# A change to a kernel

A Trainium2 kernel in Tile for eight cores. Each change is traced through the code before it is run; then its result is given, and at the end why.

## The inputs

From the reference program:

~~~python
kernel_name = 'mk_decoder_postln_d1_seqx_r8_5964ca'
~~~

The reference program's inputs, by name, type and shape, before any split over the cores:

~~~text
x: bfloat16 [4, 256, 512]
ctx_4096: bfloat16 [4, 1601, 512]
L0_attn_Wq: bfloat16 [512, 16, 32]
L0_attn_bq: bfloat16 [16, 32]
L0_attn_Wk: bfloat16 [512, 16, 8]
L0_attn_bk: bfloat16 [16, 8]
L0_attn_Wv: bfloat16 [512, 16, 8]
L0_attn_bv: bfloat16 [16, 8]
L0_xattn_Wq: bfloat16 [512, 4096]
L0_xattn_Wk: bfloat16 [512, 1024]
L0_xattn_Wv: bfloat16 [512, 1024]
L0_xattn_Wo: bfloat16 [4096, 512]
L0_xattn_q_norm_w: bfloat16 [128]
L0_xattn_k_norm_w: bfloat16 [128]
L0_ffn_router_weight: bfloat16 [64, 512]
L0_ffn_router_bias: bfloat16 [64]
L0_ffn_expert_bias: bfloat16 [64, 512]
~~~

## The kernel

This version passes the check below. Parts that the changes do not touch are left out, as marked.

~~~python
import concourse.bass as bass
import concourse.tile as tile
from concourse import mybir
from concourse.masks import make_identity
F32 = mybir.dt.float32
BF = mybir.dt.bfloat16
ALU = mybir.AluOpType
ACTF = mybir.ActivationFunctionType
AX = mybir.AxisListType
B, S, E = 4, 256, 512
NCTX = 1601
NKV = NCTX + S
HD = 128
NH = 4
G = 4
KT_START = [i * 128 for i in range(13)] + [NCTX, NCTX + 128]
KT_SIZE = [128] * 12 + [65, 128, 128]
NKT = 15
LN_EPS = 1e-5
RMS_EPS = 1e-6
def input_shard_spec():
    bat = ("core_a", "core_b")
    return {
        "x": (bat, "hbm", None),
        "ctx_4096": (bat, None, None),
        "L0_xattn_Wq": (None, "hbm"),
        "L0_xattn_Wk": (None, "hbm"),
        "L0_xattn_Wv": (None, "hbm"),
        "L0_xattn_Wo": ("hbm", None),
    }
def kernel(tc, ins, outs):
# ... lines 32 to 37 left out
    with es:
        cst = es.enter_context(tc.sbuf_pool(name="cst", bufs=1))
        big = es.enter_context(tc.sbuf_pool(name="big", bufs=1))
        wk = es.enter_context(tc.sbuf_pool(name="wk", bufs=2))
        pp = es.enter_context(tc.sbuf_pool(name="pp", bufs=6))
        ps = es.enter_context(tc.psum_pool(name="ps", bufs=1))
        def psS():
            return ps.tile([128, 2, 512], F32, name="psS", tag="S", bufs=2)
        def psO(t, dt=F32):
            return ps.tile([128, 512], dt, name=f"psO{t}", tag=f"O{t}", bufs=1)
        def psM(shape, dt=F32):
            return ps.tile(shape, dt, name="psM", tag="M", bufs=2)
        nc.scalar.preload_act_table_set("natural_log_exp_and_others")
        ident = cst.tile([128, 128], BF, name="ident")
        make_identity(nc, ident[:])
        ones_m = cst.tile([128, 128], BF, name="ones_m")
        nc.gpsimd.memset(ones_m[:], 1.0 / 128.0)
        ones_1 = cst.tile([128, 128], BF, name="ones_1")
        nc.gpsimd.memset(ones_1[:], 1.0)
        onec = cst.tile([128, 1], BF, name="onec")
# ... lines 58 to 60 left out
        x_nat = big.tile([128, E], BF, name="x_nat")
        swq = big.tile([128, 4, 16, 32], BF, name="swq")
        swk = big.tile([128, 4, 16, 8], BF, name="swk")
        swv = big.tile([128, 4, 16, 8], BF, name="swv")
        wk_sb = big.tile([128, 4, 512], BF, name="wk_sb")
        wv_sb = big.tile([128, 4, 512], BF, name="wv_sb")
        kvT = [big.tile([128, 4, 512], BF, name=f"kvT{g}") for g in range(3)]
        ctx12 = big.tile([128, E], BF, name="ctx12")
        def load_T(g):
            for c in range(4):
                nc.sync.dma_start(out=kvT[g][:, c, :], in_=ctx_d[g * 512:(g + 1) * 512, c * 128:(c + 1) * 128], transpose=True)
        ctx0 = big.tile([128, 4, E], BF, name="ctx0")
        for i in range(2):
            nc.sync.dma_start(out=ctx0[:, 2 * i:2 * i + 2, :], in_=ctx_d[i * 256:i * 256 + 256, :].rearrange("(t p) e -> p t e", p=128))
        for hp in range(2):
# ... lines 76 to 83 left out
        bq_bc = cst.tile([128, 128, 4], BF, name="bq_bc")
        nc.gpsimd.dma_start(out=bq_bc[:], in_=ins["L0_attn_bq"][:].rearrange("d (h g) -> (d h) g", g=4).partition_broadcast(128))
        bk_bc = cst.tile([128, 128], BF, name="bk_bc")
        nc.gpsimd.dma_start(out=bk_bc[:], in_=ins["L0_attn_bk"][:].rearrange("d h -> (d h)").partition_broadcast(128))
        bv_bc = cst.tile([128, 16, 8], BF, name="bv_bc")
# ... lines 89 to 91 left out
        qnw = cst.tile([128, 2], BF, name="qnw")
        nc.gpsimd.dma_start(out=qnw[:, 0:1], in_=ins["L0_xattn_q_norm_w"][:].rearrange("(p o) -> p o", o=1))
        nc.gpsimd.dma_start(out=qnw[:, 1:2], in_=ins["L0_xattn_k_norm_w"][:].rearrange("(p o) -> p o", o=1))
        rb_bc = cst.tile([128, 64], BF, name="rb_bc")
        nc.gpsimd.dma_start(out=rb_bc[:], in_=ins["L0_ffn_router_bias"][:].partition_broadcast(128))
        rw_nat = cst.tile([64, 512], BF, name="rw_nat")
        nc.gpsimd.dma_start(out=rw_nat[:], in_=ins["L0_ffn_router_weight"][:])
        eb_sb = cst.tile([64, 512], BF, name="eb_sb")
        nc.gpsimd.dma_start(out=eb_sb[:], in_=ins["L0_ffn_expert_bias"][:])
        wq_sb = big.tile([128, 4, 2048], BF, name="wq_sb")
# ... lines 102 to 104 left out
        wo_sb = big.tile([128, 16, 512], BF, name="wo_sb")
# ... lines 106 to 108 left out
        nw = cst.tile([128, 1], F32, name="nw")
        nc.vector.tensor_tensor(out=nw[:], in0=qnw[:, 0:1], in1=qnw[:, 1:2], op=ALU.mult)
        epsc = {}
        for nm_, v_ in (("ln", LN_EPS), ("rms", RMS_EPS), ("rms128", 128 * RMS_EPS)):
            e_ = cst.tile([128, 1], F32, name="eps_" + nm_)
            nc.gpsimd.memset(e_[:], v_)
            epsc[nm_] = e_
        def rsqrt(o, i, eps, p=128, scale=1.0):
            nc.scalar.activation(o, i, ACTF.Ln, bias=epsc[eps][:p], scale=scale)
            nc.scalar.activation(o, o, ACTF.Exp, scale=-0.5)
        def layernorm(dst, src, p):
            st = wk.tile([128, 6], F32, name="ln_st")
            nc.vector.bn_stats(st[:p], src)
            mv = wk.tile([128, 2], F32, name="ln_mv")
            nc.vector.bn_aggr(mv[:p], st[:p])
            rs = wk.tile([128, 1], F32, name="ln_rs")
            rsqrt(rs[:p], mv[:p, 1:2], "ln", p)
            for d in dst:
                nc.vector.tensor_scalar(out=d, in0=src, scalar1=mv[:p, 0:1], scalar2=rs[:p], op0=ALU.subtract, op1=ALU.mult)
        qkvb = cst.tile([128, 384], F32, name="qkvb")
        x1 = big.tile([128, E], F32, name="x1")
        kv12 = big.tile([128, 4, 65], BF, name="kv12")
        xl = [big.tile([128, 4, 128], BF, name=f"xl{t}") for t in range(2)]
        kT = big.tile([128, NH, NKV], BF, name="kT")
        v_sb = big.tile([128, NKT, 512], BF, name="v_sb")
        rk = big.tile([128, NH, NKT], F32, name="rk")
        kss = big.tile([128, NKT, NH], F32, name="kss")
        nc.vector.memset(kss[:, 12, :], 1.0)
        def selfattn(st_ev):
            pq = psO(0)
            for c in range(4):
                lhs = xT[:, c, :]
                for g in range(4):
                    nc.tensor.matmul(pq[:, 0:128], lhsT=lhs, rhs=swq[:, c, :, :].rearrange("p d (h g) -> p d h g", g=4)[:, :, :, g],
                                     start=(c == 0 and g == 0), stop=(c == 3 and g == 3))
            for c in range(4):
                lhs = xT[:, c, :]
                nc.tensor.matmul(pq[:, 128:256], lhsT=lhs, rhs=swk[:, c], start=(c == 0), stop=(c == 3))
            for c in range(4):
                lhs = xT[:, c, :]
                nc.tensor.matmul(pq[:, 256:384], lhsT=lhs, rhs=swv[:, c].rearrange("p e h -> p h e"), start=(c == 0), stop=(c == 3))
            with tc.issue_after(st_ev.ins):
                nc.vector.tensor_reduce(qkvb[:, 0:128], bq_bc[:], axis=AX.X, op=ALU.add)
                nc.vector.tensor_copy(qkvb[:, 128:256], bk_bc[:])
                nc.vector.tensor_copy(qkvb[:, 256:384].rearrange("p (h e) -> p e h", h=8), bv_bc[:])
            qkv = wk.tile([128, 384], BF, name="qkv")
            nc.vector.tensor_tensor(out=qkv[:], in0=pq[:, 0:384], in1=qkvb[:], op=ALU.add)
            q3 = qkv[:, 0:128].rearrange("p (d h) -> p d h", h=8)
            k3 = qkv[:, 128:256].rearrange("p (d h) -> p d h", h=8)
            v3 = qkv[:, 256:384].rearrange("p (h e) -> p h e", e=16)
            pr = wk.tile([128, 16, 16, 8], BF, name="pr", bufs=1)
            nc.vector.tensor_tensor(out=pr[:], in0=q3.unsqueeze(2).to_broadcast([128, 16, 16, 8]),
                                    in1=k3.unsqueeze(1).to_broadcast([128, 16, 16, 8]), op=ALU.mult)
            sc = wk.tile([128, 16, 16], F32, name="sc")
            nc.vector.tensor_reduce(sc[:].rearrange("p d e -> p (d e)"), pr[:].rearrange("p d e h -> p (d e) h"), axis=AX.X, op=ALU.add)
            mx = wk.tile([128, 16], F32, name="mx")
            nc.vector.tensor_reduce(mx[:], sc[:], axis=AX.X, op=ALU.max)
            nc.vector.tensor_tensor(out=sc[:], in0=sc[:], in1=mx[:].unsqueeze(2).to_broadcast([128, 16, 16]), op=ALU.subtract)
            at = wk.tile([128, 16, 16], BF, name="at")
            nc.scalar.activation(at[:], sc[:], ACTF.Exp, scale=0.25)
            sm = wk.tile([128, 16], F32, name="sm")
            nc.vector.tensor_reduce(sm[:], at[:], axis=AX.X, op=ALU.add)
            nc.vector.reciprocal(sm[:], sm[:])
            pr2 = wk.tile([128, 16, 8, 16], BF, name="pr", bufs=1)
            nc.vector.tensor_tensor(out=pr2[:], in0=at[:].unsqueeze(2).to_broadcast([128, 16, 8, 16]),
                                    in1=v3.unsqueeze(1).to_broadcast([128, 16, 8, 16]), op=ALU.mult)
            o = wk.tile([128, 16, 8], F32, name="o")
            nc.vector.tensor_reduce(o[:].rearrange("p d h -> p (d h)"), pr2[:].rearrange("p d h e -> p (d h) e"), axis=AX.X, op=ALU.add)
            nc.vector.tensor_tensor(out=o[:], in0=o[:], in1=sm[:].unsqueeze(2).to_broadcast([128, 16, 8]), op=ALU.mult)
            y = wk.tile([128, E], F32, name="y")
            nc.vector.tensor_tensor(out=y[:].rearrange("p (a g) -> p a g", g=4), in0=x_nat[:].rearrange("p (a g) -> p a g", g=4),
                                    in1=o[:].rearrange("p d h -> p (d h)").unsqueeze(2).to_broadcast([128, 128, 4]), op=ALU.add)
            layernorm([x1b[:], x1[:]], y[:], 128)
        x1b = big.tile([128, E], BF, name="x1b")
        def x1_transposes():
            pt = psM([128, 4, 128], BF)
            for c in range(4):
                nc.tensor.transpose(pt[:, c, :], x1b[:, c * 128:(c + 1) * 128], ident[:])
            nc.scalar.copy(xl[1][:], pt[:])
            pair_send(0, xl[0], xl[1][:])
        rwT = cst.tile([128, 4, 64], BF, name="rwT")
        def kv_src(kt):
            if kt < 12:
                return lambda c: kvT[kt // 4][:, c, (kt % 4) * 128:(kt % 4 + 1) * 128]
            if kt == 12:
                return lambda c: kv12[:, c, :]
            return lambda c: xl[14 - kt][:, c, :]
        def ctx12_T():
            pt = psM([128, 4, 128], BF)
            for c in range(4):
                nc.tensor.transpose(pt[:, c, :65], ctx12[:65, c * 128:(c + 1) * 128], ident[:65, :65])
            nc.scalar.copy(kv12[:], pt[:, :, :65])
        k2s = {}
        def k_proj(kts, g=None):
            lo = KT_START[kts[0]]
            n = sum(KT_SIZE[kt] for kt in kts)
            for hp in range(2):
                pk = psS()
                for j in range(2):
                    h = 2 * hp + j
                    srcs = [(0, n, lambda c: kvT[g][:, c, :])] if g is not None else \
                        [(KT_START[kt] - lo, KT_SIZE[kt], kv_src(kt)) for kt in kts]
                    for o0, sz, f in srcs:
                        for c in range(4):
                            nc.tensor.matmul(pk[:, j, o0:o0 + sz], lhsT=wk_sb[:, c, h * 128:(h + 1) * 128], rhs=f(c), start=(c == 0), stop=(c == 3))
                nc.scalar.copy(kT[:, 2 * hp:2 * hp + 2, lo:lo + n], pk[:, :, :n])
                k2 = pp.tile([128, 2, 512], BF, name="k2", bufs=4)
                nc.gpsimd.tensor_tensor(out=k2[:, :, :n], in0=kT[:, 2 * hp:2 * hp + 2, lo:lo + n], in1=kT[:, 2 * hp:2 * hp + 2, lo:lo + n], op=ALU.mult)
                k2s[kts[0], hp] = k2
        def k_ss(kts):
            lo = KT_START[kts[0]]
            pss = psM([128, 4, NH])
            for j, kt in enumerate(kts):
                o0 = KT_START[kt] - lo
                sz = KT_SIZE[kt]
                for h in range(NH):
                    nc.tensor.matmul(pss[:sz, j, h:h + 1], lhsT=k2s[kts[0], h // 2][:, h % 2, o0:o0 + sz], rhs=onec[:], start=True, stop=True)
            js = list(range(len(kts)))
            if KT_SIZE[kts[0]] < 128:
                nc.vector.tensor_copy(kss[:65, kts[0], :], pss[:65, 0, :])
                js = js[1:]
            nc.vector.tensor_copy(kss[:, kts[js[0]]:kts[js[-1]] + 1, :], pss[:, js[0]:js[-1] + 1, :])
        def v_proj(kts):
            pv = psS()
            for j, kt in enumerate(kts):
                sz = KT_SIZE[kt]
                f = kv_src(kt)
                for c in range(4):
                    nc.tensor.matmul(pv[:sz, j, :], lhsT=f(c), rhs=wv_sb[:, c, :], start=(c == 0), stop=(c == 3))
            sz = KT_SIZE[kts[0]]
            nc.scalar.copy(v_sb[:sz, kts[0]:kts[0] + len(kts), :], pv[:sz, 0:len(kts), :])
        def rk_calc(lo, hi):
            rsqrt(rk[:, :, lo:hi].rearrange("p h k -> p k h"), kss[:, lo:hi, :], "rms128")
        def pair_send(si, dst, src):
            for arm in tc.SwitchCoreId([mybir.EngineType.Pool]):
                peer = arm.logical ^ 1
                ph = logical_to_physical_core_id(peer % TRN2_NUM_CORES_PER_NODE, arm.node_id_4, trn_type="TRN2")
                pa = PhysicalAddress.from_phys(ph)
                mask = get_dma_mask_from_physical(arm.pa.phys, ph)
                cc.remote_dma(dst[:], src, remote_sem=cc.sems[si], pid=pa.pnc, routing_id=arm.pa.rid, dma_engine_mask=mask)
            cc.wait_inc(cc.sems[si], 16, acquire=[dst[:]])
        xT = big.tile([128, 4, 128], BF, name="xT")
        warm = psO(1)
        for _ in range(20):
            nc.tensor.matmul(warm[:, 0:128], lhsT=ones_1[:], rhs=ones_1[:], start=True, stop=True)
        for i in range(4):
            if i % 2 == 0:
                pt = psM([128, 4, 128], BF)[:]
            else:
                pt = psO(i // 2, BF)[:].rearrange("p (c n) -> p c n", c=4)
            for c in range(4):
                nc.tensor.transpose(pt[:, c, :], ctx0[:, i, c * 128:(c + 1) * 128], ident[:])
            st_ev = (nc.scalar.copy, nc.vector.tensor_copy)[i % 2](kvT[0][:, :, i * 128:(i + 1) * 128], pt)
        k_proj([0, 1, 2, 3], 0)
        pt = psM([128, 4, 128], BF)
        for c in range(4):
            nc.tensor.transpose(pt[:, c, :], x_nat[:, c * 128:(c + 1) * 128], ident[:])
        nc.vector.tensor_copy(xT[:], pt[:])
        v_proj([0, 1])
        selfattn(st_ev)
        v_proj([2, 3])
        ctx12_T()
        k_proj([4, 5, 6, 7], 1)
        k_ss([0, 1, 2, 3])
        v_proj([4, 5])
        v_proj([6, 7])
        gath = big.tile([128, 8, E], BF, name="gath")
        nc.gpsimd.memset(gath[:], 0.0)
        x3 = gath[:, 0, :]
        send = big.tile([128, E], BF, name="send")
        recv = big.tile([128, E], BF, name="recv")
        fl_all = big.tile([128, 8, 16], F32, name="fl_all")
        cc_stack = ExitStack()
        cc = cc_stack.enter_context(tc.collective(replica_groups=[list(range(8))], sems=4,
                                                  shared_outs=[xl[0][:], recv[:], gath[:, 1:8, :], fl_all[:]]))
# ... lines 284 to 288 left out
        qT = big.tile([128, NH, 2, 512], BF, name="qT")
        q_st = {}
        def q_part(h, t, g):
# ... lines 292 to 297 left out
            if g == 3:
                qn = pp.tile([128, 512], BF, name="qn", bufs=5)
                nc.vector.tensor_copy(qn[:], pq[:].rearrange("p g n -> p (g n)"))
                q2 = pp.tile([128, 512], BF, name="q2", bufs=4)
                nc.vector.tensor_tensor(out=q2[:], in0=qn[:], in1=qn[:], op=ALU.mult)
                q_st[h, t] = (qn, q2)
        def q_proj(h, t):
            for g in range(4):
                q_part(h, t, g)
        def q_norm(h, t, late=False):
            qn, q2 = q_st[h, t]
            pn = psM([128, 512]) if late else psO(t)
            nc.tensor.matmul(pn[:], lhsT=ones_m[:], rhs=q2[:], start=True, stop=True)
            rq = pp.tile([128, 512], F32, name="rq", tag="rr", bufs=3)
            rsqrt(rq[:], pn[:], "rms")
            nc.vector.scalar_tensor_tensor(out=qT[:, h, t, :], in0=qn[:], scalar=nw[:, 0:1], in1=rq[:], op0=ALU.mult, op1=ALU.mult)
        pt = psM([128, 4, 64], BF)
        for c in range(4):
            nc.tensor.transpose(pt[:, c, :], rw_nat[:, c * 128:(c + 1) * 128], ident[:64, :64])
        nc.vector.tensor_copy(rwT[:], pt[:])
        q_proj(0, 1)
        q_proj(1, 1)
        k_proj([12, 13])
        q_norm(0, 1)
        q_proj(2, 1)
        v_proj([12])
        v_proj([13])
        q_norm(1, 1)
        q_proj(3, 1)
        k_ss([8, 9, 10, 11])
        rk_calc(0, 12)
        q_norm(2, 1)
        q_proj(0, 0)
        q_norm(3, 1)
        k_proj([14])
        k_ss([12, 13])
        q_proj(1, 0)
        q_norm(0, 0)
        v_proj([14])
        q_proj(2, 0)
        q_norm(1, 0)
        k_ss([14])
        rk_calc(12, 15)
        q_proj(3, 0)
        pn_ = psM([128, 64])
        for c in range(4):
            nc.tensor.matmul(pn_[:], lhsT=ones_1[:], rhs=rwT[:, c, :], start=(c == 0), stop=(c == 3))
        nsrw = cst.tile([128, 64], F32, name="nsrw")
        nc.vector.tensor_scalar(out=nsrw[:], in0=pn_[:], scalar1=-1.0, scalar2=None, op0=ALU.mult)
        wacc = big.tile([128, 2, E], F32, name="wacc")
        passes = [(0, (0, 1)), (1, (0, 1)), (2, (0, 1)), (3, (0,)), (3, (1,))]
        items = [(p, kt) for p in range(len(passes)) for kt in range(NKT)]
        st_ = {}
        def emit_S(i):
            p, kt = items[i]
            h, ts = passes[p]
            sz, st = KT_SIZE[kt], KT_START[kt]
            s_ps = psS()
            for j, t in enumerate(ts):
                nc.tensor.matmul(s_ps[:sz, j, :], lhsT=kT[:, h, st:st + sz], rhs=qT[:, h, t, :], start=True, stop=True)
            pt_ = pp.tile([128, 2, 512], BF, name="p", bufs=4)
            n = len(ts)
            nc.scalar.activation(pt_[:sz, :n, :], s_ps[:sz, :n, :], ACTF.Exp, scale=rk[:sz, h, kt:kt + 1])
            st_[i] = pt_
            if kt == 1:
                acc = pp.tile([128, 2, 512], BF, name="acc", bufs=2)
                st_["acc", p] = acc
                nc.vector.tensor_tensor(out=acc[:, :n], in0=st_[i - 1][:, :n], in1=pt_[:, :n], op=ALU.add)
            elif kt > 1 and i != len(items) - 1:
                acc = st_["acc", p]
                nc.vector.tensor_tensor(out=acc[:sz, :n], in0=acc[:sz, :n], in1=pt_[:sz, :n], op=ALU.add)
        def emit_PV(i):
            p, kt = items[i]
            h, ts = passes[p]
            sz = KT_SIZE[kt]
            if kt == 0:
                for t in ts:
                    st_["O", p, t] = psO(t)
            for j, t in enumerate(ts):
                nc.tensor.matmul(st_["O", p, t][:], lhsT=v_sb[:sz, kt, h * 128:(h + 1) * 128], rhs=st_[i][:sz, j, :], start=(kt == 0), stop=(kt == NKT - 1))
        def evac_O(p):
            for t in passes[p][1]:
                oU = pp.tile([128, 512], BF, name="oU", bufs=2)
                nc.vector.tensor_copy(oU[:], st_["O", p, t][:])
                st_["oU", p, t] = oU
        def sums(p):
            for j, t in enumerate(passes[p][1]):
                pz = psM([128, 4])
                for g in range(4):
                    nc.tensor.matmul(pz[:, g:g + 1], lhsT=st_["acc", p][:, j, g * 128:(g + 1) * 128], rhs=onec[:], start=True, stop=True)
                nc.vector.reciprocal(rsum[:, h_of(p, t)], pz[:])
                dg = pp.tile([128, 4, 128], BF, name="dg", bufs=2)
                nc.gpsimd.tensor_tensor(out=dg[:], in0=ident[:].unsqueeze(1).to_broadcast([128, 4, 128]),
                                        in1=rsum[:, h_of(p, t)].unsqueeze(2).to_broadcast([128, 4, 128]), op=ALU.mult)
                st_["dg", p, t] = dg
        def norm(p):
            for j, t in enumerate(passes[p][1]):
                pb = psM([128, 512])
                nc.tensor.matmul(pb[:], lhsT=ones_1[:], rhs=st_["dg", p, t][:].rearrange("p g n -> p (g n)"), start=True, stop=True)
                oT = pp.tile([128, 512], BF, name="oT", bufs=3)
                nc.vector.tensor_tensor(out=oT[:], in0=st_["oU", p, t][:], in1=pb[:], op=ALU.mult)
                st_["oT", p, t] = oT
        rsum = big.tile([128, 8, 4], F32, name="rsum")
        def h_of(p, t):
            return passes[p][0] * 2 + t
        def final_norm(p, t):
            pz = psM([128, 512])
            nc.tensor.matmul(pz[:], lhsT=ones_1[:], rhs=st_["acc", p][:, 0, :], start=True, stop=False)
            nc.tensor.matmul(pz[:], lhsT=ones_1[:], rhs=st_[len(items) - 1][:, 0, :], start=False, stop=True)
            rz = pp.tile([128, 512], F32, name="rz", tag="rr", bufs=3)
            oT = pp.tile([128, 512], BF, name="oT", bufs=3)
            for k in range(2):
                nc.scalar.activation(rz[:, k * 256:k * 256 + 256], pz[:, k * 256:k * 256 + 256], ACTF.Ln)
            for k in range(2):
                nc.scalar.activation(rz[:, k * 256:k * 256 + 256], rz[:, k * 256:k * 256 + 256], ACTF.Exp, scale=-1.0)
            for k in range(2):
                nc.vector.tensor_tensor(out=oT[:, k * 256:k * 256 + 256], in0=st_["O", p, t][:, k * 256:k * 256 + 256], in1=rz[:, k * 256:k * 256 + 256], op=ALU.mult)
            st_["oT", p, t] = oT
        def wo(p, t):
            h, ts = passes[p]
            pw = psM([128, E])
            for g in range(4):
                nc.tensor.matmul(pw[:], lhsT=st_["oT", p, t][:, g * 128:(g + 1) * 128], rhs=wo_sb[:, h * 4 + g, :], start=(g == 0), stop=(g == 3))
            if h == 0:
                if t == 1:
                    nc.vector.tensor_tensor(out=wacc[:, t, :], in0=pw[:], in1=x1[:], op=ALU.add)
                else:
                    nc.vector.tensor_copy(wacc[:, t, :], pw[:])
            elif h < NH - 1:
                nc.vector.tensor_tensor(out=wacc[:, t, :], in0=pw[:], in1=wacc[:, t, :], op=ALU.add)
            return pw
        def tail(pw, x3):
            yb = wk.tile([128, 2, 256], BF, name="yb", bufs=1)
            st = wk.tile([128, 2, 6], F32, name="st2")
            nc.vector.bn_stats(st[:, 0, :], pw[0][:, 0:256])
            nc.scalar.copy(yb[:, 0, :], pw[0][:, 0:256])
            nc.scalar.copy(yb[:, 1, :], pw[1][:, 0:256])
            nc.vector.bn_stats(st[:, 1, :], pw[1][:, 0:256])
            mv = wk.tile([128, 2], F32, name="ln_mv")
            nc.vector.bn_aggr(mv[:], st[:])
            pt = psM([128, 4, 128], BF)
            for c in range(4):
                nc.tensor.transpose(pt[:, c, :], yb[:, c // 2, (c % 2) * 128:(c % 2) * 128 + 128], ident[:])
            yT = wk.tile([128, 4, 128], BF, name="yT", bufs=1)
            nc.vector.tensor_copy(yT[:], pt[:])
            rs = wk.tile([128, 1], F32, name="ln_rs")
# ... lines 444 to 447 left out
            lg = wk.tile([128, 64], F32, name="lg")
            nc.vector.scalar_tensor_tensor(out=lg[:], in0=nsrw[:], scalar=mv[:, 0:1], in1=pl[:, 0:64], op0=ALU.mult, op1=ALU.add)
            nc.vector.scalar_tensor_tensor(out=lg[:], in0=lg[:], scalar=rs[:], in1=rb_bc[:], op0=ALU.mult, op1=ALU.add)
            t8 = wk.tile([128, 8], F32, name="t8")
            nc.vector.max(t8[:], lg[:])
            nm = wk.tile([128, 1], F32, name="nm")
            nc.vector.tensor_scalar(out=nm[:], in0=t8[:, 0:1], scalar1=-1.0, scalar2=None, op0=ALU.mult)
            lr = wk.tile([128, 64], F32, name="lr")
            nc.vector.match_replace(lr[:], t8[:], lg[:], -3.3e38)
            ea = wk.tile([128, 64], F32, name="ea")
            z = wk.tile([128, 1], F32, name="z")
            nc.scalar.activation(ea[:], lg[:], ACTF.Exp, bias=nm[:], accum_out=z[:])
            w = wk.tile([128, 64], BF, name="w")
            ws = wk.tile([128, 1], F32, name="ws")
            nc.vector.scalar_tensor_tensor(out=w[:], in0=lr[:], scalar=-3e38, in1=ea[:], op0=ALU.is_le, op1=ALU.mult, accum_out=ws[:])
            d = wk.tile([128, 1], F32, name="d")
            nc.vector.tensor_scalar(out=d[:], in0=ws[:], scalar1=z[:], scalar2=rs[:], op0=ALU.add, op1=ALU.mult)
            dm = wk.tile([128, 128], BF, name="dm")
# ... lines 466 to 468 left out
            wT = wk.tile([64, 128], BF, name="wT")
            nc.vector.tensor_copy(wT[:], pwt[:])
            rz = wk.tile([128, 1], F32, name="rz1")
            nc.vector.reciprocal(rz[:], z[:])
            rz2 = wk.tile([128, 1], F32, name="rz2")
            nc.vector.tensor_scalar(out=rz2[:], in0=rz[:], scalar1=rz[:], scalar2=None, op0=ALU.mult)
            lrz = wk.tile([128, 1], F32, name="lrz")
            nc.scalar.activation(lrz[:], rz[:], ACTF.Ln)
            pb = (psS(), psS())
            for k in range(2):
                nc.tensor.matmul(pb[k][:, 0, 0:256], lhsT=dm[:], rhs=yb[:, k, :], start=True, stop=False)
            for k in range(2):
                nc.tensor.matmul(pb[k][:, 0, 0:256], lhsT=wT[:], rhs=eb_sb[:, k * 256:k * 256 + 256], start=False, stop=True)
            st3 = wk.tile([128, 2, 6], F32, name="st2")
            for k in range(2):
                nc.vector.bn_stats(st3[:, k, :], pb[k][:, 0, 0:256])
            mv3 = wk.tile([128, 2], F32, name="ln_mv")
            nc.vector.bn_aggr(mv3[:], st3[:])
            rs3 = wk.tile([128, 1], F32, name="ln_rs")
            nc.scalar.activation(rs3[:], mv3[:, 1:2], ACTF.Ln, bias=epsc["ln"][:], scale=rz2[:])
            nc.scalar.activation(rs3[:], rs3[:], ACTF.Exp, scale=-0.5, bias=lrz[:])
            nb = wk.tile([128, 1], F32, name="nb")
            nc.vector.tensor_scalar(out=nb[:], in0=mv3[:, 0:1], scalar1=rs3[:], scalar2=-1.0, op0=ALU.mult, op1=ALU.mult)
            nc.vector.tensor_scalar(out=x3[:, 0:256], in0=pb[0][:, 0, 0:256], scalar1=mv3[:, 0:1], scalar2=rs3[:], op0=ALU.subtract, op1=ALU.mult)
            nc.scalar.activation(x3[:, 256:512], pb[1][:, 0, 0:256], ACTF.Identity, scale=rs3[:], bias=nb[:])
        def true_max_path():
            mt = big.tile([128, 512], F32, name="mt")
            mb = big.tile([128, 512], F32, name="mb")
            acc = big.tile([128, 512], BF, name="facc")
            for h in range(NH):
                for t in range(2):
                    def scores(kt):
                        sz, st = KT_SIZE[kt], KT_START[kt]
                        s_ps = psS()
                        nc.tensor.matmul(s_ps[:sz, 0, :], lhsT=kT[:, h, st:st + sz], rhs=qT[:, h, t, :], start=True, stop=True)
                        return s_ps, sz
# ... lines 505 to 508 left out
                    mtb = wk.tile([128, 512], BF, name="yb", bufs=1)
# ... lines 510 to 513 left out
                    mq = wk.tile([128, 4], F32, name="mq")
                    nc.vector.tensor_reduce(mq[:], pt[:], axis=AX.X, op=ALU.max)
                    dg = pp.tile([128, 4, 128], BF, name="dg", bufs=2)
# ... lines 517 to 522 left out
                    for kt in range(NKT):
                        s_ps, sz = scores(kt)
                        d_ = pp.tile([128, 512], F32, name="rz", tag="rr", bufs=3)
                        nc.vector.scalar_tensor_tensor(out=d_[:sz], in0=s_ps[:sz, 0, :], scalar=rk[:sz, h, kt:kt + 1], in1=mb[:sz], op0=ALU.mult, op1=ALU.subtract)
                        p_ = pp.tile([128, 2, 512], BF, name="p", bufs=4)
# ... lines 528 to 535 left out
                    rz = pp.tile([128, 512], F32, name="rz", tag="rr", bufs=3)
                    nc.vector.reciprocal(rz[:], pz[:])
                    oT = pp.tile([128, 512], BF, name="oT", bufs=3)
# ... lines 539 to 548 left out
            with tc.collective(replica_groups=[list(range(8))], sems=2, shared_outs=[wq_sb[:]]) as c2:
                inc = c2.remote_dma_broadcast_einops(ex[0], send[:], remote_sem=c2.sems[0], repeat="R p f -> S p R f")
                c2.wait_inc(c2.sems[0], inc, acquire=[ex[0]])
                pid = nc.vector.partition_id()
                bt = nc.vector.snap(pid // 2)
# ... lines 554 to 556 left out
                for k in range(2):
                    y_ = big.tile([128, 256], F32, name=f"fy{k}")
# ... lines 559 to 561 left out
                inc = c2.remote_dma_broadcast_einops(ex[1], send[:], remote_sem=c2.sems[1], repeat="R p f -> S p R f")
                c2.wait_inc(c2.sems[1], inc, acquire=[ex[1]])
            store(ex[1])
        def gather_root():
            for arm in tc.SwitchCoreId([mybir.EngineType.Pool]):
                rank = arm.logical % 8
                if rank == 0:
                    total = 0
                    for r in range(1, 8):
                        src = logical_to_physical_core_id((arm.logical + r) % TRN2_NUM_CORES_PER_NODE, arm.node_id_4, trn_type="TRN2")
                        total += bin(get_dma_mask_from_physical(src, arm.pa.phys)).count("1")
                    cc.wait_inc(cc.sems[2], total, acquire=[gath[:, 1:8, :]])
                else:
                    root = arm.logical - rank
# ... lines 576 to 581 left out
        def store(g_):
            ov = out[:].rearrange("b (u p) e -> p (b u) e", u=2)
            nc.sync.dma_start(out=ov[:, 0:4], in_=g_[:, 0:4, :])
            nc.scalar.dma_start(out=ov[:, 4:8], in_=g_[:, 4:8, :])
        def send_partner(pw):
            nc.vector.tensor_tensor(out=send[:], in0=pw[:], in1=wacc[:, 0, :], op=ALU.add)
            pair_send(1, recv, send[:])
            nc.gpsimd.tensor_tensor(out=wacc[:, 1, :], in0=wacc[:, 1, :], in1=recv[:], op=ALU.add)
            hi = big.tile([128, E], BF, name="wr_hi")
            lo = big.tile([128, E], BF, name="wr_lo")
            nc.gpsimd.tensor_copy(hi[:], wacc[:, 1, :])
            nc.gpsimd.tensor_tensor(out=lo[:], in0=wacc[:, 1, :], in1=hi[:], op=ALU.subtract)
            st_["wr"] = (hi, lo)
        def final_wo():
            pw = (psO(0), psM([128, 512]))
            for k in range(2):
                for j in range(2):
                    nc.tensor.matmul(pw[k][:, 0:256], lhsT=ident[:], rhs=st_["wr"][j][:, k * 256:k * 256 + 256], start=(j == 0), stop=False)
            st_["pw"] = pw
        hooks = {}
        def hook(p, kt, f):
            hooks.setdefault((p, kt), []).append(f)
        hook(0, 8, lambda: q_norm(2, 0, True))
        hook(1, 9, lambda: q_norm(3, 0, True))
        for p_ in range(4):
            hook(p_ + 1, 3 if p_ < 2 else 4, lambda p_=p_: norm(p_))
            for t_ in passes[p_][1]:
                if p_ < 3:
                    hook(p_ + 1, (5 if p_ < 2 else 6) + 2 * t_, lambda p_=p_, t_=t_: wo(p_, t_))
        hook(4, 5, lambda: send_partner(wo(3, 0)))
        emit_S(0)
        emit_S(1)
        for i in range(len(items)):
            p, kt = items[i]
            if i + 2 < len(items):
                emit_S(i + 2)
            if kt == 0 and p > 0:
                evac_O(p - 1)
                sums(p - 1)
            emit_PV(i)
            for f in hooks.get(items[i], []):
                f()
        final_wo()
        final_norm(4, 1)
        warm = psS()
        for _ in range(6):
            nc.tensor.matmul(warm[:, 0, :], lhsT=ones_1[:], rhs=wo_sb[:, 0, :], start=True, stop=True)
        pw = st_["pw"]
        for k in range(2):
            for g in range(4):
                nc.tensor.matmul(pw[k][:, 0:256], lhsT=st_["oT", 4, 1][:, g * 128:(g + 1) * 128],
                                 rhs=wo_sb[:, 12 + g, k * 256:k * 256 + 256], start=False, stop=(g == 3))
        pz2 = psM([128, 4])
        for g in range(4):
            nc.tensor.matmul(pz2[:, g:g + 1], lhsT=st_["acc", 4][:, 0, g * 128:(g + 1) * 128], rhs=onec[:], start=True, stop=False)
            nc.tensor.matmul(pz2[:, g:g + 1], lhsT=st_[len(items) - 1][:, 0, g * 128:(g + 1) * 128], rhs=onec[:], start=False, stop=True)
        nc.vector.reciprocal(rsum[:, h_of(4, 1)], pz2[:])
        lim = big.tile([128, 4], F32, name="lim")
        nc.vector.tensor_reduce(lim[:, 0:1], rsum[:].rearrange("p a b -> p (a b)"), axis=AX.X, op=ALU.max)
        nc.vector.tensor_reduce(lim[:, 1:2], rsum[:].rearrange("p a b -> p (a b)"), axis=AX.X, op=ALU.min)
        nc.vector.tensor_scalar(out=lim[:, 2:3], in0=lim[:, 0:1], scalar1=1e25, scalar2=None, op0=ALU.is_gt)
        flb = big.tile([128, 1], BF, name="flb")
        nc.vector.scalar_tensor_tensor(out=flb[:], in0=lim[:, 1:2], scalar=1e-30, in1=lim[:, 2:3], op0=ALU.is_lt, op1=ALU.max)
        pf = psM([128, 1])
        nc.tensor.matmul(pf[:], lhsT=ones_1[:], rhs=flb[:], start=True, stop=True)
        fl = big.tile([128, 16], F32, name="fl")
        nc.vector.tensor_copy(fl[:], pf[:].to_broadcast([128, 16]))
        inc = cc.remote_dma_broadcast_einops(fl_all[:], fl[:], remote_sem=cc.sems[3], repeat="R p f -> S p R f")
        cc.wait_inc(cc.sems[3], inc, acquire=[fl_all[:]])
        tail(pw, x3)
        flt = big.tile([1, 1], F32, name="flt")
        nc.vector.tensor_reduce(flt[:], fl_all[0:1].rearrange("p r f -> p (r f)"), axis=AX.X, op=ALU.add)
        fli = big.tile([1, 1], mybir.dt.int32, name="fli")
        nc.vector.tensor_copy(fli[:], flt[:])
        gather_root()
        bad = nc.values_load(fli[0:1, 0:1], min_val=0, max_val=1 << 20)
        with tc.If(bad > 0):
            true_max_path()
~~~

## The check

Each version is built for the chip and then run in the instruction-level simulator with its race detector on. The run must end, and the outputs must be finite and agree with the reference within bounds. A version can fail by a data race, a semaphore race, a deadlock, NaN or inf, wrong values, a read of memory that it has not written, or a refusal by the build. The simulator fills memory that was never written with NaN and refuses most reads of bytes that still belong to an earlier tile. Tile gives a tile its slot at its first write; tiles of one tag take their slots in the order in which the code first writes them, while other ready work may be reordered; a deadlock over slots is found when the kernel is built.

## Change 1, to the kernel above

~~~diff
--- before.py
+++ after.py
@@ -134,13 +134,12 @@
         rk = big.tile([128, NH, NKT], F32, name="rk")
         kss = big.tile([128, NKT, NH], F32, name="kss")
         nc.vector.memset(kss[:, 12, :], 1.0)
+        swqs = big.tile([128, 4, 128], BF, name="swqs")
         def selfattn(st_ev):
             pq = psO(0)
             for c in range(4):
                 lhs = xT[:, c, :]
-                for g in range(4):
-                    nc.tensor.matmul(pq[:, 0:128], lhsT=lhs, rhs=swq[:, c, :, :].rearrange("p d (h g) -> p d h g", g=4)[:, :, :, g],
-                                     start=(c == 0 and g == 0), stop=(c == 3 and g == 3))
+                nc.tensor.matmul(pq[:, 0:128], lhsT=lhs, rhs=swqs[:, c, :], start=(c == 0), stop=(c == 3))
             for c in range(4):
                 lhs = xT[:, c, :]
                 nc.tensor.matmul(pq[:, 128:256], lhsT=lhs, rhs=swk[:, c], start=(c == 0), stop=(c == 3))
@@ -148,6 +147,8 @@
                 lhs = xT[:, c, :]
                 nc.tensor.matmul(pq[:, 256:384], lhsT=lhs, rhs=swv[:, c].rearrange("p e h -> p h e"), start=(c == 0), stop=(c == 3))
             with tc.issue_after(st_ev.ins):
+                with nc.allow_low_precision("summed weights round to bf16 like the weights themselves"):
+                    nc.vector.tensor_reduce(swqs[:].rearrange("p c a -> p (c a)"), swq[:].rearrange("p c d (h g) -> p (c d h) g", g=4), axis=AX.X, op=ALU.add)
                 nc.vector.tensor_reduce(qkvb[:, 0:128], bq_bc[:], axis=AX.X, op=ALU.add)
                 nc.vector.tensor_copy(qkvb[:, 128:256], bk_bc[:])
                 nc.vector.tensor_copy(qkvb[:, 256:384].rearrange("p (h e) -> p e h", h=8), bv_bc[:])
@@ -211,13 +212,15 @@
                     for o0, sz, f in srcs:
                         for c in range(4):
                             nc.tensor.matmul(pk[:, j, o0:o0 + sz], lhsT=wk_sb[:, c, h * 128:(h + 1) * 128], rhs=f(c), start=(c == 0), stop=(c == 3))
-                nc.scalar.copy(kT[:, 2 * hp:2 * hp + 2, lo:lo + n], pk[:, :, :n])
-                k2 = pp.tile([128, 2, 512], BF, name="k2", bufs=4)
-                nc.gpsimd.tensor_tensor(out=k2[:, :, :n], in0=kT[:, 2 * hp:2 * hp + 2, lo:lo + n], in1=kT[:, 2 * hp:2 * hp + 2, lo:lo + n], op=ALU.mult)
-                k2s[kts[0], hp] = k2
-        def k_ss(kts):
+                k_out(pk, hp, lo, n, kts[0])
+        def k_out(pk, hp, lo, n, kt0):
+            nc.scalar.copy(kT[:, 2 * hp:2 * hp + 2, lo:lo + n], pk[:, :, :n])
+            k2 = pp.tile([128, 2, 512], BF, name="k2", bufs=4)
+            nc.gpsimd.tensor_tensor(out=k2[:, :, :n], in0=kT[:, 2 * hp:2 * hp + 2, lo:lo + n], in1=kT[:, 2 * hp:2 * hp + 2, lo:lo + n], op=ALU.mult)
+            k2s[kt0, hp] = k2
+        def k_ss(kts, late=False):
             lo = KT_START[kts[0]]
-            pss = psM([128, 4, NH])
+            pss = psO(1)[:, 0:16].rearrange("p (a b) -> p a b", a=4) if late else psM([128, 4, NH])[:]
             for j, kt in enumerate(kts):
                 o0 = KT_START[kt] - lo
                 sz = KT_SIZE[kt]
@@ -259,14 +262,21 @@
             for c in range(4):
                 nc.tensor.transpose(pt[:, c, :], ctx0[:, i, c * 128:(c + 1) * 128], ident[:])
             st_ev = (nc.scalar.copy, nc.vector.tensor_copy)[i % 2](kvT[0][:, :, i * 128:(i + 1) * 128], pt)
-        k_proj([0, 1, 2, 3], 0)
+        pks = (psS(), psS())
+        for half in range(2):
+            for h in range(NH):
+                for c in range(4):
+                    nc.tensor.matmul(pks[h // 2][:, h % 2, half * 256:half * 256 + 256], lhsT=wk_sb[:, c, h * 128:(h + 1) * 128],
+                                     rhs=kvT[0][:, c, half * 256:half * 256 + 256], start=(c == 0), stop=(c == 3))
+        for hp in range(2):
+            k_out(pks[hp], hp, 0, 512, 0)
         pt = psM([128, 4, 128], BF)
         for c in range(4):
             nc.tensor.transpose(pt[:, c, :], x_nat[:, c * 128:(c + 1) * 128], ident[:])
         nc.vector.tensor_copy(xT[:], pt[:])
         v_proj([0, 1])
+        v_proj([2, 3])
         selfattn(st_ev)
-        v_proj([2, 3])
         ctx12_T()
         k_proj([4, 5, 6, 7], 1)
         k_ss([0, 1, 2, 3])
@@ -320,61 +330,88 @@
         k_proj([12, 13])
         q_norm(0, 1)
         q_proj(2, 1)
+        q_norm(1, 1)
+        q_proj(3, 1)
         v_proj([12])
         v_proj([13])
-        q_norm(1, 1)
-        q_proj(3, 1)
+        q_norm(2, 1)
         k_ss([8, 9, 10, 11])
         rk_calc(0, 12)
-        q_norm(2, 1)
         q_proj(0, 0)
         q_norm(3, 1)
-        k_proj([14])
-        k_ss([12, 13])
         q_proj(1, 0)
         q_norm(0, 0)
-        v_proj([14])
         q_proj(2, 0)
         q_norm(1, 0)
-        k_ss([14])
-        rk_calc(12, 15)
-        q_proj(3, 0)
-        pn_ = psM([128, 64])
+        k_proj([14])
+        k_ss([12, 13], True)
+        v_proj([14])
+        q_norm(2, 0)
+        pn_ = psO(1)
         for c in range(4):
-            nc.tensor.matmul(pn_[:], lhsT=ones_1[:], rhs=rwT[:, c, :], start=(c == 0), stop=(c == 3))
+            nc.tensor.matmul(pn_[:, 0:64], lhsT=ones_1[:], rhs=rwT[:, c, :], start=(c == 0), stop=(c == 3))
         nsrw = cst.tile([128, 64], F32, name="nsrw")
-        nc.vector.tensor_scalar(out=nsrw[:], in0=pn_[:], scalar1=-1.0, scalar2=None, op0=ALU.mult)
+        nc.vector.tensor_scalar(out=nsrw[:], in0=pn_[:, 0:64], scalar1=-1.0, scalar2=None, op0=ALU.mult)
         wacc = big.tile([128, 2, E], F32, name="wacc")
         passes = [(0, (0, 1)), (1, (0, 1)), (2, (0, 1)), (3, (0,)), (3, (1,))]
-        items = [(p, kt) for p in range(len(passes)) for kt in range(NKT)]
+        pairs = [(0, 1), (2, 3), (4, 5), (6, 7), (8, 9), (10, 11), (13, 14), (12,)]
+        items = [(p, i) for p in range(len(passes)) for i in range(NKT if p < 3 else len(pairs))]
         st_ = {}
-        def emit_S(i):
-            p, kt = items[i]
-            h, ts = passes[p]
-            sz, st = KT_SIZE[kt], KT_START[kt]
+        def slots(p, i):
+            if p < 3:
+                return [(i, 0), (i, 1)]
+            return [(kt, passes[p][1][0]) for kt in pairs[i]]
+        def emit_S(n):
+            p, i = items[n]
+            h = passes[p][0]
             s_ps = psS()
-            for j, t in enumerate(ts):
+            pt_ = pp.tile([128, 2, 512], BF, name="p", bufs=4)
+            sl = slots(p, i)
+            for j, (kt, t) in enumerate(sl):
+                sz, st = KT_SIZE[kt], KT_START[kt]
                 nc.tensor.matmul(s_ps[:sz, j, :], lhsT=kT[:, h, st:st + sz], rhs=qT[:, h, t, :], start=True, stop=True)
-            pt_ = pp.tile([128, 2, 512], BF, name="p", bufs=4)
-            n = len(ts)
-            nc.scalar.activation(pt_[:sz, :n, :], s_ps[:sz, :n, :], ACTF.Exp, scale=rk[:sz, h, kt:kt + 1])
-            st_[i] = pt_
-            if kt == 1:
+            if p < 3:
+                nc.scalar.activation(pt_[:sz], s_ps[:sz], ACTF.Exp, scale=rk[:sz, h, kt:kt + 1])
+            else:
+                for j, (kt, t) in enumerate(sl):
+                    sz = KT_SIZE[kt]
+                    nc.scalar.activation(pt_[:sz, j, :], s_ps[:sz, j, :], ACTF.Exp, scale=rk[:sz, h, kt:kt + 1])
+            st_[p, i] = pt_
+            if i == 1:
                 acc = pp.tile([128, 2, 512], BF, name="acc", bufs=2)
                 st_["acc", p] = acc
-                nc.vector.tensor_tensor(out=acc[:, :n], in0=st_[i - 1][:, :n], in1=pt_[:, :n], op=ALU.add)
-            elif kt > 1 and i != len(items) - 1:
+                nc.vector.tensor_tensor(out=acc[:], in0=st_[p, 0][:], in1=pt_[:], op=ALU.add)
+            elif 1 < i < (NKT, NKT, NKT, 7, 6)[p]:
                 acc = st_["acc", p]
-                nc.vector.tensor_tensor(out=acc[:sz, :n], in0=acc[:sz, :n], in1=pt_[:sz, :n], op=ALU.add)
-        def emit_PV(i):
-            p, kt = items[i]
-            h, ts = passes[p]
-            sz = KT_SIZE[kt]
-            if kt == 0:
-                for t in ts:
+                nc.vector.tensor_tensor(out=acc[:sz], in0=acc[:sz], in1=pt_[:sz], op=ALU.add)
+        def emit_PV(n):
+            p, i = items[n]
+            h = passes[p][0]
+            last = i == (NKT if p < 3 else len(pairs)) - 1
+            if i == 0:
+                for t in passes[p][1]:
                     st_["O", p, t] = psO(t)
-            for j, t in enumerate(ts):
-                nc.tensor.matmul(st_["O", p, t][:], lhsT=v_sb[:sz, kt, h * 128:(h + 1) * 128], rhs=st_[i][:sz, j, :], start=(kt == 0), stop=(kt == NKT - 1))
+            sl = slots(p, i)
+            for j, (kt, t) in enumerate(sl):
+                sz = KT_SIZE[kt]
+                first = i == 0 and (p < 3 or j == 0)
+                nc.tensor.matmul(st_["O", p, t][:], lhsT=v_sb[:sz, kt, h * 128:(h + 1) * 128], rhs=st_[p, i][:sz, j, :],
+                                 start=first, stop=last and (p < 3 or j == len(sl) - 1))
+        def sum_src(p, t):
+            a = st_["acc", p]
+            if p < 3:
+                return [a[:, t, :]]
+            src = [a[:, 0, :], a[:, 1, :]]
+            if p == 4:
+                src += [st_[p, 6][:, 0, :], st_[p, 6][:, 1, :]]
+            return src + [st_[p, 7][:KT_SIZE[12], 0, :]]
+        def col_sums(p, t):
+            pz = psM([128, 4])
+            src = sum_src(p, t)
+            for g in range(4):
+                for k, a in enumerate(src):
+                    nc.tensor.matmul(pz[:, g:g + 1], lhsT=a[:, g * 128:(g + 1) * 128], rhs=onec[:a.shape[0]], start=(k == 0), stop=(k == len(src) - 1))
+            nc.vector.reciprocal(rsum[:, h_of(p, t)], pz[:])
         def evac_O(p):
             for t in passes[p][1]:
                 oU = pp.tile([128, 512], BF, name="oU", bufs=2)
@@ -382,10 +419,7 @@
                 st_["oU", p, t] = oU
         def sums(p):
             for j, t in enumerate(passes[p][1]):
-                pz = psM([128, 4])
-                for g in range(4):
-                    nc.tensor.matmul(pz[:, g:g + 1], lhsT=st_["acc", p][:, j, g * 128:(g + 1) * 128], rhs=onec[:], start=True, stop=True)
-                nc.vector.reciprocal(rsum[:, h_of(p, t)], pz[:])
+                col_sums(p, t)
                 dg = pp.tile([128, 4, 128], BF, name="dg", bufs=2)
                 nc.gpsimd.tensor_tensor(out=dg[:], in0=ident[:].unsqueeze(1).to_broadcast([128, 4, 128]),
                                         in1=rsum[:, h_of(p, t)].unsqueeze(2).to_broadcast([128, 4, 128]), op=ALU.mult)
@@ -400,10 +434,14 @@
         rsum = big.tile([128, 8, 4], F32, name="rsum")
         def h_of(p, t):
             return passes[p][0] * 2 + t
+        def final_sums():
+            pz = psM([128, 512])
+            src = sum_src(4, 1)
+            for k, a in enumerate(src):
+                nc.tensor.matmul(pz[:], lhsT=ones_1[:a.shape[0]], rhs=a, start=(k == 0), stop=(k == len(src) - 1))
+            st_["pz"] = pz
         def final_norm(p, t):
-            pz = psM([128, 512])
-            nc.tensor.matmul(pz[:], lhsT=ones_1[:], rhs=st_["acc", p][:, 0, :], start=True, stop=False)
-            nc.tensor.matmul(pz[:], lhsT=ones_1[:], rhs=st_[len(items) - 1][:, 0, :], start=False, stop=True)
+            pz = st_["pz"]
             rz = pp.tile([128, 512], F32, name="rz", tag="rr", bufs=3)
             oT = pp.tile([128, 512], BF, name="oT", bufs=3)
             for k in range(2):
@@ -426,7 +464,7 @@
             elif h < NH - 1:
                 nc.vector.tensor_tensor(out=wacc[:, t, :], in0=pw[:], in1=wacc[:, t, :], op=ALU.add)
             return pw
-        def tail(pw, x3):
+        def tail(pw, x3, mid=None):
             yb = wk.tile([128, 2, 256], BF, name="yb", bufs=1)
             st = wk.tile([128, 2, 6], F32, name="st2")
             nc.vector.bn_stats(st[:, 0, :], pw[0][:, 0:256])
@@ -479,6 +517,8 @@
                 nc.tensor.matmul(pb[k][:, 0, 0:256], lhsT=dm[:], rhs=yb[:, k, :], start=True, stop=False)
             for k in range(2):
                 nc.tensor.matmul(pb[k][:, 0, 0:256], lhsT=wT[:], rhs=eb_sb[:, k * 256:k * 256 + 256], start=False, stop=True)
+            if mid:
+                mid()
             st3 = wk.tile([128, 2, 6], F32, name="st2")
             for k in range(2):
                 nc.vector.bn_stats(st3[:, k, :], pb[k][:, 0, 0:256])
@@ -586,69 +626,75 @@
         def send_partner(pw):
             nc.vector.tensor_tensor(out=send[:], in0=pw[:], in1=wacc[:, 0, :], op=ALU.add)
             pair_send(1, recv, send[:])
-            nc.gpsimd.tensor_tensor(out=wacc[:, 1, :], in0=wacc[:, 1, :], in1=recv[:], op=ALU.add)
+        def split_own():
             hi = big.tile([128, E], BF, name="wr_hi")
             lo = big.tile([128, E], BF, name="wr_lo")
             nc.gpsimd.tensor_copy(hi[:], wacc[:, 1, :])
             nc.gpsimd.tensor_tensor(out=lo[:], in0=wacc[:, 1, :], in1=hi[:], op=ALU.subtract)
-            st_["wr"] = (hi, lo)
+            st_["wr"] = (hi, lo, recv)
         def final_wo():
             pw = (psO(0), psM([128, 512]))
             for k in range(2):
-                for j in range(2):
+                for j in range(3):
                     nc.tensor.matmul(pw[k][:, 0:256], lhsT=ident[:], rhs=st_["wr"][j][:, k * 256:k * 256 + 256], start=(j == 0), stop=False)
             st_["pw"] = pw
         hooks = {}
         def hook(p, kt, f):
             hooks.setdefault((p, kt), []).append(f)
-        hook(0, 8, lambda: q_norm(2, 0, True))
-        hook(1, 9, lambda: q_norm(3, 0, True))
+        def pre(p, f):
+            hooks.setdefault(("pre", p), []).append(f)
+        hook(0, 0, lambda: q_norm(3, 0, True))
         for p_ in range(4):
-            hook(p_ + 1, 3 if p_ < 2 else 4, lambda p_=p_: norm(p_))
-            for t_ in passes[p_][1]:
-                if p_ < 3:
-                    hook(p_ + 1, (5 if p_ < 2 else 6) + 2 * t_, lambda p_=p_, t_=t_: wo(p_, t_))
-        hook(4, 5, lambda: send_partner(wo(3, 0)))
+            hook(p_ + 1, (3, 3, 2, 2)[p_], lambda p_=p_: norm(p_))
+            if p_ < 3:
+                hook(p_ + 1, (5, 5, 4)[p_], lambda p_=p_: wo(p_, 0))
+                pre(p_ + 2, lambda p_=p_: wo(p_, 1))
+        hook(4, 0, split_own)
+        hook(4, 3, lambda: send_partner(wo(3, 0)))
         emit_S(0)
         emit_S(1)
-        for i in range(len(items)):
-            p, kt = items[i]
-            if i + 2 < len(items):
-                emit_S(i + 2)
-            if kt == 0 and p > 0:
+        q_proj(3, 0)
+        k_ss([14], True)
+        rk_calc(12, 15)
+        for n in range(len(items)):
+            p, i = items[n]
+            if n + 2 < len(items):
+                emit_S(n + 2)
+            if i == 0 and p > 0:
                 evac_O(p - 1)
                 sums(p - 1)
-            emit_PV(i)
-            for f in hooks.get(items[i], []):
+                for f in hooks.get(("pre", p), []):
+                    f()
+            if n == len(items) - 2:
+                final_sums()
+            emit_PV(n)
+            for f in hooks.get(items[n], []):
                 f()
         final_wo()
         final_norm(4, 1)
         warm = psS()
-        for _ in range(6):
+        for _ in range(3):
             nc.tensor.matmul(warm[:, 0, :], lhsT=ones_1[:], rhs=wo_sb[:, 0, :], start=True, stop=True)
         pw = st_["pw"]
         for k in range(2):
             for g in range(4):
                 nc.tensor.matmul(pw[k][:, 0:256], lhsT=st_["oT", 4, 1][:, g * 128:(g + 1) * 128],
                                  rhs=wo_sb[:, 12 + g, k * 256:k * 256 + 256], start=False, stop=(g == 3))
-        pz2 = psM([128, 4])
-        for g in range(4):
-            nc.tensor.matmul(pz2[:, g:g + 1], lhsT=st_["acc", 4][:, 0, g * 128:(g + 1) * 128], rhs=onec[:], start=True, stop=False)
-            nc.tensor.matmul(pz2[:, g:g + 1], lhsT=st_[len(items) - 1][:, 0, g * 128:(g + 1) * 128], rhs=onec[:], start=False, stop=True)
-        nc.vector.reciprocal(rsum[:, h_of(4, 1)], pz2[:])
-        lim = big.tile([128, 4], F32, name="lim")
-        nc.vector.tensor_reduce(lim[:, 0:1], rsum[:].rearrange("p a b -> p (a b)"), axis=AX.X, op=ALU.max)
-        nc.vector.tensor_reduce(lim[:, 1:2], rsum[:].rearrange("p a b -> p (a b)"), axis=AX.X, op=ALU.min)
-        nc.vector.tensor_scalar(out=lim[:, 2:3], in0=lim[:, 0:1], scalar1=1e25, scalar2=None, op0=ALU.is_gt)
-        flb = big.tile([128, 1], BF, name="flb")
-        nc.vector.scalar_tensor_tensor(out=flb[:], in0=lim[:, 1:2], scalar=1e-30, in1=lim[:, 2:3], op0=ALU.is_lt, op1=ALU.max)
-        pf = psM([128, 1])
-        nc.tensor.matmul(pf[:], lhsT=ones_1[:], rhs=flb[:], start=True, stop=True)
-        fl = big.tile([128, 16], F32, name="fl")
-        nc.vector.tensor_copy(fl[:], pf[:].to_broadcast([128, 16]))
-        inc = cc.remote_dma_broadcast_einops(fl_all[:], fl[:], remote_sem=cc.sems[3], repeat="R p f -> S p R f")
-        cc.wait_inc(cc.sems[3], inc, acquire=[fl_all[:]])
-        tail(pw, x3)
+        def check_sums():
+            col_sums(4, 1)
+            lim = big.tile([128, 4], F32, name="lim")
+            nc.vector.tensor_reduce(lim[:, 0:1], rsum[:].rearrange("p a b -> p (a b)"), axis=AX.X, op=ALU.max)
+            nc.vector.tensor_reduce(lim[:, 1:2], rsum[:].rearrange("p a b -> p (a b)"), axis=AX.X, op=ALU.min)
+            nc.vector.tensor_scalar(out=lim[:, 2:3], in0=lim[:, 0:1], scalar1=1e25, scalar2=None, op0=ALU.is_gt)
+            flb = big.tile([128, 1], BF, name="flb")
+            nc.vector.scalar_tensor_tensor(out=flb[:], in0=lim[:, 1:2], scalar=1e-30, in1=lim[:, 2:3], op0=ALU.is_lt, op1=ALU.max)
+            pf = psM([128, 1])
+            nc.tensor.matmul(pf[:], lhsT=ones_1[:], rhs=flb[:], start=True, stop=True)
+            fl = big.tile([128, 16], F32, name="fl")
+            nc.vector.tensor_copy(fl[:], pf[:].to_broadcast([128, 16]))
+            inc = cc.remote_dma_broadcast_einops(fl_all[:], fl[:], remote_sem=cc.sems[3], repeat="R p f -> S p R f")
+            cc.wait_inc(cc.sems[3], inc, acquire=[fl_all[:]])
+        tail(pw, x3, check_sums)
         flt = big.tile([1, 1], F32, name="flt")
         nc.vector.tensor_reduce(flt[:], fl_all[0:1].rearrange("p r f -> p (r f)"), axis=AX.X, op=ALU.add)
         fli = big.tile([1, 1], mybir.dt.int32, name="fli")
~~~

### Trace

1. The hunks in order.
- Setup and `selfattn`: new SBUF tile `swqs` [128, 4, 128] bf16, 1024 bytes per partition. Sixteen q matmuls into `pq[:, 0:128]` become four with `rhs=swqs[:, c, :]`. A `tensor_reduce` into `swqs` is added in the `issue_after` block.
- `k_proj` is split into `k_out`. `k_ss` gains `late`, taking tag O1 rather than M.
- The first K projection runs in two 256-column halves over two psS tiles. `v_proj([2, 3])` moves before `selfattn`.
- Projections are reordered; `pn_` moves to tag O1.
- Attention items: passes 3 and 4 take two key tiles per item, with keys (p, i). `sum_src`, `col_sums` and `final_sums` are new.
- `tail` gains `mid`. `send_partner` loses the add of `recv`, and `final_wo` uses three identity matmuls for each 256-column half.
- Hooks move; `check_sums` now runs inside `tail`.

2. K halves. `pks[h // 2][:, h % 2, half * 256:half * 256 + 256]`: for half 0, h 0, c runs 0..3 into columns 0..255 of one bank. Does the start at half 1 (columns 256..511, same bank) spoil half 0? The group of half 0 has finished all four matmuls by then. The Trainium skill's PSUM page says that a first matmul clears the bits of the bank, not its data. The finished sums stay, and `k_out` reads all 512 columns after h 3 of half 1. Both psS slots are held and then freed by `scalar.copy`. Sound.

3. Bank sharing in `pq`. q, k and v groups occupy columns 0..127, 128..255 and 256..383, each completed before the next start. The same rule keeps them intact.

4. Who writes `swqs` before its first read? In code order, `selfattn(st_ev)` first runs `pq = psO(0)` and then, for c = 0, `nc.tensor.matmul(pq[:, 0:128], lhsT=lhs, rhs=swqs[:, c, :], start=(c == 0), stop=(c == 3))`. That reads `swqs[:, 0, :]`, 128 bf16 on 128 partitions; c = 1 and 2 read the next slices and c = 3 reads `swqs[:, 3, :]`. The four k and four v matmuls follow. Only then comes `with tc.issue_after(st_ev.ins):` with `nc.vector.tensor_reduce(swqs[:]...`.
   `selfattn` is called once. The tile is created by an added line just above the function, and no other added line writes the name; unchanged hidden lines cannot name a tile that did not exist.

5. Could the framework turn the order round? Dependencies come from each tile's access history in the order traced. The matmul is recorded with no earlier writer, and the reduce afterwards is a write after a read. So the edge makes the reduce wait for the matmuls; it gives the matmuls no producer. Does `issue_after` help? It adds an edge from `st_ev.ins`, a VectorE `tensor_copy` (i = 3 picks index 1), to the VectorE instructions in the block. It says when the reduce may issue after that copy and puts nothing on TensorE behind the reduce.
   The old contents of that block, the writes of `qkvb`, were safe after the matmuls because their reader `in1=qkvb[:]` comes after the block. `swqs` has its reader before it. The slot is also given only at the first write, so the four reads name a tile that holds no slot and no data.

6. The reduce itself: input viewed as (c d h) by g, 4·16·8 = 512 outputs of 4 elements; output 512 elements. 512 matches 4·128, and the low-precision guard is present. The column order (d h) agrees with `q3`. The operand is legal; only its place is wrong.

7. `k_ss([12, 13], True)`: `psO(1)[:, 0:16]` as [128, 4, 4]. `kss[:65, 12]` copies 65 rows and `kss[:, 13]` copies the rest, with the memset covering rows 65..127. k2 tiles: (12, 0), (12, 1), (14, 0), (14, 1) fill four buffers, and those of 8 were read earlier. No slot cycle is seen. The tags inside `q_part` are partly left out.

8. Late projections: `rk_calc(12, 15)` follows `emit_S(1)`, which reads rk columns 0 and 1. Column 12 is first read by `emit_S(12)`, issued at n = 10. qT of head 3 is written at hook (0, 0) and first read in pass 3. Ordered correctly.

9. Paired items. Pass 3, i = 0: slots (0, t 0), (1, t 0); PV starts at j = 0 only. i = 6: kt 13, 14. i = 7: kt 12, one slot, 65 rows, stop at j = 0. Sums for pass 3: `acc` takes i 0..6, then `st_[3, 7][:65]`. For pass 4: `acc` takes i 0..5, plus both halves of i 6 and 65 rows of i 7. All 15 tiles are counted once. `final_sums` is called at n = len − 2, after `emit_S(len − 1)` ran at n = len − 3, so `st_[4, 7]` exists. The p tag has four buffers with items 6 and 7 of pass 4 the last users, so nothing later takes their slots before `check_sums`, apart from the fallback.

10. Output: `wo(2, 1)` runs as pre hook of pass 4, before `split_own` at (4, 0). `wo(2, 0)` at (3, 4) precedes `send_partner` at (4, 3). `recv` is acquired by `wait_inc` before `final_wo` reads it as bf16; its direct addition is equivalent. oT lives: (1, 1), then (2, 0), (2, 1), three at most. M tag: `pz` and `pw[1]` are the two live tiles; `pz` is released after `final_norm`, and `pw[1]` early in `tail`. The lines between are partly left out.

11. Weighing. The rest of the rewrite traces as consistent. The fault of steps 4 and 5 is certain on every schedule: four matmuls consume `swqs` with no writer before them. Had the bytes merely been fill, NaN would spread through qkv and x1, but the access comes first, whether tracing, slot assignment or the simulator objects. The forecast is a read of memory never written.

Verdict before the run: it reads memory that it has not written, or goes out of bounds (chance of passing: 3 in 100).

### Result

The version read memory that it had not written, or went out of bounds.

~~~text
concourse.bass_interp.WorkerFailure: Worker process crashed during simulation: 1 (exit code 1), 2 (exit code 1), 3 (exit code 1), 4 (exit code 1), 5 (exit code 1), 6 (exit code 1), 7 (exit code 1), 8 (exit code 1)
Worker 1 raised RuntimeError: Attempt to read data for sbuf tensor swqs_191 (id: 43) accessed memory that's uninitialized
(The other workers' errors are in this exception's `raised`, and on stderr.)
~~~

## Trying a fix

Steps 4 and 5 found this fault: the uninitialized `swqs_191` (id 43), reported by worker 1, is the tile their matmuls read before any write. The `tensor_reduce` must be traced before the q matmuls; at the head of `selfattn` it still follows `st_ev`.

~~~diff
--- before.py
+++ after.py
@@ -137,4 +137,7 @@
         swqs = big.tile([128, 4, 128], BF, name="swqs")
         def selfattn(st_ev):
+            with tc.issue_after(st_ev.ins):
+                with nc.allow_low_precision("summed weights round to bf16 like the weights themselves"):
+                    nc.vector.tensor_reduce(swqs[:].rearrange("p c a -> p (c a)"), swq[:].rearrange("p c d (h g) -> p (c d h) g", g=4), axis=AX.X, op=ALU.add)
             pq = psO(0)
             for c in range(4):
@@ -148,6 +151,4 @@
                 nc.tensor.matmul(pq[:, 256:384], lhsT=lhs, rhs=swv[:, c].rearrange("p e h -> p h e"), start=(c == 0), stop=(c == 3))
             with tc.issue_after(st_ev.ins):
-                with nc.allow_low_precision("summed weights round to bf16 like the weights themselves"):
-                    nc.vector.tensor_reduce(swqs[:].rearrange("p c a -> p (c a)"), swq[:].rearrange("p c d (h g) -> p (c d h) g", g=4), axis=AX.X, op=ALU.add)
                 nc.vector.tensor_reduce(qkvb[:, 0:128], bq_bc[:], axis=AX.X, op=ALU.add)
                 nc.vector.tensor_copy(qkvb[:, 128:256], bk_bc[:])
~~~

The reduce now fills all 512 columns of `swqs` before the four q matmuls are traced, so each gets a real producer edge. The edge from `st_ev` points backwards to a copy already traced, so it closes no cycle, and no tile or byte is added. What remains is a second fault hidden behind the early stop: the bf16 rounding of the summed weights, or the moved hooks and left-out lines of the tail. Those traced as consistent, so passing is likely. Chance of passing: 84 in 100.

The patched version passed the check.

The run confirms the cure: with the reduce traced first, the q matmuls have a producer, and the bf16 sums stay within the check's bounds. It proves nothing about a chip, where the patched version was not run. No order beyond the missing one is added between engines. The k and v groups, which do not need `swqs`, still stand behind the q group; tracing them first, then the reduce and after it the q group, would give the q matmuls the same producer.

## Why change 1 failed

Tile draws its edges from the accesses in the order in which the code makes them, so a writer traced after its reader becomes a write after a read and supplies nothing. That rule comes from the framework's description of its access history; the runs agree with it. Before the change the q matmuls read `swq` itself, and needed no sum computed on chip. On a chip (not run) the failing version would multiply by whatever bytes SBUF held.

The trace in hindsight. The forecast was right. Step 4 decided it, and step 5 closed the escape through `issue_after`.

Three details are false, and none touches the verdict. Step 8 says that `emit_S(1)` reads rk columns 0 and 1: it reads column 1, and `emit_S(0)` reads column 0. Step 8 also has `qT` of head 3 written at hook (0, 0): that is only its t = 0 half, and `q_norm(3, 1)` writes the other half before the item loop. Step 10 counts three live oT tiles: `wo(1, 1)` is a pre hook of pass 3 and comes before `norm(2)` at (3, 2), so at most two are live in the three buffers.

Recounted: passes 3 and 4 cover 7·2 + 1 = 15 key tiles each, and `emit_S(12)` is issued at n = 10, after `rk_calc(12, 15)`.

Step 11 left open whether tracing, slot assignment or the simulator would object; the message shows it was the simulator, so the missing slot named in step 5 did not stop the build. Steps 7 and 10 leaned partly on left-out lines. The patched version differs from the failing one only in where the reduce stands, so its pass leaves the rewrites of steps 2 and 7 to 10 unfaulted in the simulator.

To carry over. When a change gives an instruction a new precomputed operand, check that the instruction writing it comes earlier in the code than the one reading it. In Tile a writer placed later becomes a write after a read, and `issue_after` orders only the engine of its own instruction.
